# A change to a kernel

A Trainium2 kernel in raw Bass. Each change is traced through the code before it is run; then its result is given, and at the end why.

## The inputs

From the reference program:

~~~python
kernel_name = 'mk_prb_d1_jaxref_r8_c9dc63'
_drawn_inputs = setup_inputs
def setup_inputs(seed: int=0):
    np.random.seed(seed)
    _w = jnp.asarray
    def _L0_attn_setup():
        import jax, jax.numpy as jnp
        import numpy as np
        HEADS = 16
        SCALE = 8.0
        EPS = 1e-12
        def _l2norm(t):
            n = jnp.sqrt(jnp.sum(t * t, axis=-1, keepdims=True))
            return t / jnp.maximum(n, EPS)
        key = jax.random.key(seed)
        k0, k1, k2, k3, k4 = jax.random.split(key, 5)
        b, n, d = (1, 512, 128)
        w_scale = 1.0 / np.sqrt(d)
        return {'x': jax.random.normal(k0, (b, n, d), dtype=jnp.float32), 'Wq': jax.random.normal(k1, (d, d), dtype=jnp.float32) * w_scale, 'Wk': jax.random.normal(k2, (d, d), dtype=jnp.float32) * w_scale, 'Wv': jax.random.normal(k3, (d, d), dtype=jnp.float32) * w_scale, 'Wo': jax.random.normal(k4, (d, d), dtype=jnp.float32) * w_scale}
    _L0_attn_in = _L0_attn_setup()
    def _L0_ffn_setup():
        import jax, jax.numpy as jnp
        import numpy as np
        B, S, H, M, E, K = (4, 256, 128, 512, 8, 2)
        key = jax.random.key(seed)
        ks = jax.random.split(key, 6)
        x = jax.random.normal(ks[0], (B, S, H), dtype=jnp.float32)
        Wr = jax.random.normal(ks[1], (E, H), dtype=jnp.float32) * (1.0 / np.sqrt(H))
        W1 = jax.random.normal(ks[2], (E, M, H), dtype=jnp.float32) * np.sqrt(2.0 / (H + M))
        b1 = jax.random.normal(ks[3], (E, M), dtype=jnp.float32) * 1e-06
        W2 = jax.random.normal(ks[4], (E, H, M), dtype=jnp.float32) * np.sqrt(2.0 / (H + M))
        b2 = jax.random.normal(ks[5], (E, H), dtype=jnp.float32) * 1e-06
        return {'x': x, 'Wr': Wr, 'W1': W1, 'b1': b1, 'W2': W2, 'b2': b2}
    _L0_ffn_in = _L0_ffn_setup()
    _d = {'L0_attn_x': _L0_attn_in['x'], 'L0_attn_Wq': _L0_attn_in['Wq'], 'L0_attn_Wk': _L0_attn_in['Wk'], 'L0_attn_Wv': _L0_attn_in['Wv'], 'L0_attn_Wo': _L0_attn_in['Wo'], 'L0_ffn_Wr': _L0_ffn_in['Wr'], 'L0_ffn_W1': _L0_ffn_in['W1'], 'L0_ffn_b1': _L0_ffn_in['b1'], 'L0_ffn_W2': _L0_ffn_in['W2'], 'L0_ffn_b2': _L0_ffn_in['b2']}
    _x0 = _d['L0_attn_x']
    _d['L0_attn_x'] = jax.random.normal(jax.random.fold_in(jax.random.key(seed), 1), (16, 512, 128), dtype=_x0.dtype)
    del _x0
    return _d
def setup_inputs(seed=0):
    import zlib
    import numpy as np
    out = dict(_drawn_inputs(seed))
    spreads = {}
    factors = {}
    for name, (base, spread) in spreads.items():
        noise = np.random.default_rng([zlib.crc32(name.encode()), seed]).standard_normal(out[name].shape)
        drawn = base * np.exp(spread * noise) if base else spread * noise
        out[name] = jnp.asarray(drawn.astype(out[name].dtype))
    for name, factor in factors.items():
        out[name] = (out[name] * factor).astype(out[name].dtype)
    return out
~~~

## The kernel

This version passes the check below. Parts that the changes do not touch are left out, as marked.

~~~python
from contextlib import ExitStack
import concourse.bass as bass
from concourse import mybir
P = 128
ALU = mybir.AluOpType
ACT = mybir.ActivationFunctionType
AX = mybir.AxisListType
F32 = mybir.dt.float32
F16 = mybir.dt.float16
I32 = mybir.dt.int32
U16 = mybir.dt.uint16
def build(nc, x, Wq, Wk, Wv, Wo, Wr, W1, b1, W2_, b2, out):
    NB, N, D = x.shape
    E, M, _ = W1.shape
    H, DH = 16, D // 16
    TB = N // P
    T = NB * TB
    QH, NQ = 4, H // 4
# ... lines 19 to 36 left out
    UP = 64.0
    NQK = 2 * H
    WV0, WEND = E + 2 * D, E + 3 * D
    B1C, W2C, B2C = M, M + MC, 2 * M + MC
    WX = B2C + D
# ... lines 42 to 64 left out
    WV_PARTS = [(0, 0, QH), (QH * DH, 2 * QH, QH)]
    for o in range(2):
        for h in range(2):
            WV_PARTS.append(((2 * QH + QH * o + 2 * h) * DH, 2 * QH * o + QH + 2 * (1 - h), 2))
    def row_group(piece):
        return int(piece[3]) if piece[1] == "A" else int(piece[3]) ^ 2
    VW = 2 * DH + 2
    with ExitStack() as ctx:
        def sb(name, shape, dt=F32):
            return ctx.enter_context(nc.sbuf_tensor(name, shape, dt))
        def sem(name):
            return ctx.enter_context(nc.semaphore(name))
# ... lines 77 to 82 left out
        xn_rows = dram("xn_rows", [NB, N, 2 * D], U16)
        xn_cols = dram("xn_cols", [NB, D, N])
        slot_x = dram("slot_x", [SLOTS + E * FT, 2 * D], U16)
        slot_y = dram("slot_y", [SLOTS, D])
# ... lines 87 to 89 left out
        before = sb("before", [P, P], F16)
# ... lines 91 to 96 left out
        wo = sb("wo", [P, D])
        wexp = sb("wexp", [P, E, WX])
        b1n = sb("b1n", [E * MC, P])
        acc = sb("acc", [P, T, D])
# ... lines 101 to 106 left out
        xs = sb("xs", [P, 2, 2, TB, D])
# ... lines 108 to 111 left out
        xns = sb("xns", [P, 2, TB, D])
        xts = sb("xts", [P, 2, 2, N])
        logits = sb("logits", [P, T, E])
        norms = sb("norms", [P, T, NQK])
        vp = xts[:].rearrange("p a s n -> p (a s n)")[:, 0:2 * TB * H // 2 * VW].rearrange("p (a m x) -> p a m x", a=2, x=VW)
# ... lines 117 to 121 left out
        sq = flat_prob[:, 2 * M:2 * M + 4 * TB * 2 * D].rearrange("p (a s t c) -> p a s t c", a=2, s=2, t=TB)
        split = flat_prob[:, 12 * N:12 * N + 2 * TB * D].bitcast(U16)\
# ... lines 124 to 126 left out
        both = sb("both", [P, T, E], F16)
# ... lines 128 to 150 left out
        qn = sb("qn", [P, NQK, DH])
        dup = sb("dup", [P, TB, 2, H, 4 * DH], F16)
        qks = sb("qks", [P, 2, 2, NQ, N], F16)
        v = sb("v", [P, 2, TB * H, VW])
# ... lines 155 to 161 left out
        rows = sb("rows", [P, 2, TOPK, TB, D])
# ... lines 163 to 168 left out
        sums = flat_rows[:, 1024:1280].rearrange("p (s t h) -> p s t h", s=2, t=TB)
# ... lines 170 to 176 left out
        assert 2 * MC * FT + 2 * WX <= 3 * UW and D == P and NB * TB * E == 512
        psum = ctx.enter_context(nc.psum_tensor("psum", [P, 8, 512], F32))
        flat_psum = psum[:].rearrange("p a n -> p (a n)")
        score = [psum[:, 3 * s:3 * s + 3, :].rearrange("p a b -> p (a b)") for s in range(2)]
        ps_o, ps_out, ps_pc = psum[:, 6, :], psum[:, 7, :], psum[:, 7, :]
        ps_last = [ps_out, psum[:, 5, :]]
        ps_pick = psum[:, 7, 0:FFN_TILES]
        made = sem("made")
# ... lines 185 to 188 left out
        tr_done, xts_ready, joint_done, sq_ready, ss_ready = sems("tr_done xts_ready joint_done sq_ready ss_ready")
        norms_ready, halves, sel, selected = sems("norms_ready halves sel selected")
# ... lines 191 to 197 left out
        xt_in, proj_done, rn_done, qn_done, proj_evac = sems("xt_in proj_done rn_done qn_done proj_evac")
        hi_done, dup_done = sems("hi_done dup_done")
        qk_turned = [sem(f"qk_turned{t}") for t in range(TB)]
        scored, exp_done, masked, lo_done = sems("scored exp_done masked lo_done")
# ... lines 202 to 212 left out
        def known(i, value):
            return isinstance(i, int) and i == value
# ... lines 215 to 257 left out
        def _(sp):
# ... lines 259 to 285 left out
            sp.dma_start(wall[:, E:E + D], Wq).then_inc(w_in, 16)
            sp.dma_start(wall[:, E + D:WV0], Wk).then_inc(w_in, 16)
            load_x(1, 1)
            for first, head, heads in WV_PARTS:
                sp.dma_start(wall[:, WV0 + first:WV0 + first + heads * DH], Wv[:, head * DH:(head + heads) * DH])\
                    .then_inc(wv_in, 16)
            stage_a(sp, step)
            def load_xt(b):
                if some(TB * b):
                    sp.wait_ge(proj_done, TB * b)
# ... lines 296 to 300 left out
            b2_all = b2.rearrange("e d -> (e d)").rearrange("(a e d) -> a e d", a=1, e=E).broadcast_to([P, E, D])
            sp.dma_start(wexp[:, :, B2C:WX], b2_all).then_inc(b2_in, 16)
            for g in range(QH):
                for o in range(2):
                    for side, head in enumerate((2 * QH * o + g, 2 * QH * o + QH + (g ^ 2))):
                        r = 32 * g + 2 * DH * o + DH * side
                        sp.dma_start(wo[r:r + DH, :], Wo[DH * head:DH * (head + 1), :]).then_inc(wo_in, 16)
            sp.wait_ge(blank_made, 2)
            spare = slot_x[TOPK * T * P:SLOTS, :].rearrange("(p r) d -> p (r d)", p=P)
            sp.dma_start(spare, blank.bitcast(U16)[:, 0:2 * D * (SLOTS // P - TOPK * T)]).then_inc(spared, 16)
# ... lines 311 to 318 left out
            def turn_qk(b, i, par):
                t = tile_of(b, i)
                tiles, units = counted_by(sp, TB * b + i + 1), counted_by(sp, UN * (b - 1))
                sp.wait_ge(made, 1)
                sp.wait_ge(dup_done, tiles)
                if some(b - 1):
                    sp.wait_ge(scored, units)
                sp.wait_ge(made, 1)
                to = qks[:, par].rearrange("p s q n -> p (s q) n")[:, :, t * P:(t + 1) * P]
                sp.dma_start_transpose(to, dup[:, t].rearrange("p s h c -> p (s h c)")).then_inc(qk_turned[t], 16)
            for t in range(TB):
                turn_qk(0, t, 0)
            sp.wait_ge(norms_ready, NB)
# ... lines 332 to 355 left out
            def body(b, par, second=False, last=False):
# ... lines 357 to 367 left out
                else:
                    if not known(b, HALF):
                        count = counted_by(sp, MOVES * (b - 1))
                        sp.wait_ge(made, 1)
# ... lines 372 to 413 left out
        def _(pool):
# ... lines 415 to 425 left out
            pool.memset(ones[:], 1.0).then_inc(made, 1)
            pool.wait_ge(made, 1)
# ... lines 428 to 432 left out
            pool.affine_select(out=barred[:], in_=barred[:], compare_op=ALU.is_ge, fill=-60000.0, base=HP,
                               pattern=[[1, HP]], channel_multiplier=-1).then_inc(made, 1)
# ... lines 435 to 442 left out
            pool.memset(v[:, :, :, DH:DH + 1], 1.0)
# ... lines 444 to 448 left out
            pool.memset(cnt[:], 0.0).then_inc(made, 1)
# ... lines 450 to 457 left out
            def sum_squares(i, par):
# ... lines 459 to 461 left out
                for s in range(2):
                    b = 2 * i + s
                    src = sq[:, par, s].rearrange("p t (h d) -> p t h d", d=DH)
                    count = counted_by(pool, TB * (b + 1))
                    pool.wait_ge(made, 1)
                    pool.wait_ge(sq_ready, count)
                    if some(b):
                        count = counted_by(pool, b)
                        pool.wait_ge(ss_ready, count)
# ... lines 471 to 475 left out
                    if some(b - 1):
                        pool.wait_ge(norms_ready, b - 1)
                    pool.tensor_tensor(sums[:, s], quarter_sums[:, :, :, 0], quarter_sums[:, :, :, 1], ALU.add)\
                        .then_inc(ss_ready, 1)
# ... lines 480 to 490 left out
            pool.memset(vp[0:HP, :, :, DH:DH + 1], 1.0).then_inc(vp_made, 1)
# ... lines 492 to 499 left out
            def move(m, j, o, back, early=False):
                if o == 0:
# ... lines 502 to 504 left out
                    if back:
                        pool.tensor_copy(idx[:, j], slots[:, at(TB * m, TB), :]).then_inc(idx_ready, 1)
                        count = counted_by(pool, m + 1)
                        pool.wait_ge(made, 1)
                        pool.wait_ge(idx_ready, count)
                        count = counted_by(pool, MOVES * (m - 1))
                        pool.wait_ge(made, 1)
# ... lines 512 to 522 left out
            def exps_done(count):
                count = counted_by(pool, count)
                pool.wait_ge(made, 1)
# ... lines 526 to 544 left out
                for k in range(UN):
                    mask(b, k)
                    if known(b, 0) and k == 1:
                        pad_last_tiles()
                    if known(b, 0) and k == 5:
                        pool.wait_ge(routed, 1)
                        pool.wait_ge(padded, 16)
                    if not second and not known(b, 0):
                        send(b, k)
                        continue
                    order = [[BACKS.index(u)] if u in BACKS else [] for u in range(UN)]
                    if known(b, 0):
                        order = [[], [], [], [], [], [0], [1, 2], [3], [4, 5], [6], [7], []]
                    if last:
                        order = [[0, 1], [2, 3], [4, 5], [6, 7]] + [[]] * (UN - 4)
                    for o in order[k]:
                        move(b, par, o, second)
            def at_tile(k, phase):
                if phase == 0:
                    if some(k - 1):
                        count = counted_by(pool, k - 1)
                        pool.wait_ge(made, 1)
                        pool.wait_ge(y_done, count)
                elif phase == 3:
                    count = counted_by(pool, MC * (k + 1))
                    pool.wait_ge(made, 1)
                    pool.wait_ge(gelu_done, count)
                else:
                    count = counted_by(pool, 2 * k + phase)
                    pool.wait_ge(made, 1)
                    pool.wait_ge(hid_done, count)
            def paced(m, j, k, back):
                if back:
                    beats = ((0, 0), (0, 2), (1, 0), (1, 1), (2, 0), (2, 1), (2, 3), (3, 1)) if j == 0 else \
                        ((0, 2), (1, 0), (1, 2), (1, 3), (2, 1), (2, 3), (3, 0), (3, 2))
                else:
                    beats = (0, 0), (0, 1), (0, 3), (1, 0), (1, 2), (1, 3), (2, 1), (2, 2)
                for o in range(MOVES):
                    tile, phase = beats[o]
                    if some(k + tile + 1):
                        at_tile(k + tile, phase)
                    move(m, j, o, back, early=back)
            def between():
                for piece in range(SENT, MOVES * NB):
                    beats = (0, 0), (0, 2), (0, 3), (1, 1), (1, 3), (2, 0), (2, 2)
                    at_beat = piece - SENT - LEAD
                    if some(at_beat + 1):
                        tile, phase = beats[at_beat % 7]
                        at_tile(3 * (at_beat // 7) + tile, phase)
                    move(piece // MOVES, piece // MOVES % 2, piece % MOVES, False)
                for s in range(2):
                    pool.wait_ge(y_out[s], 16 * ((COVER + 1 - s) // 2))
                for j in range(2):
                    paced(j, j, RETURN0 + 3 * j, True)
                with pool.Fori(1, HALF // 2) as i:
                    for j in range(2):
                        paced(2 * i + j, j, 7 * i + 3 * j + RETURN0, True)
            attention(pool, body, between, each=True)
        @block.scalar
        def _(act):
            def deviation(i):
                for s in range(2):
                    act.wait_ge(mv_ready, 2 * i + s + 1)
                    act.activation(std[:, s], mv[:, s, :, 1], ACT.Sqrt).then_inc(std_ready, 1)
            def part_rows(i, s):
                act.wait_ge(xn_ready, 2 * i + s + 1)
                if some(16 * i):
                    act.wait_ge(rows_out[s], 16 * i)
                act.copy(split[:, s], whole[:, s]).then_inc(split_done, 1)
            def squares(i, par, s):
                for t in range(TB):
                    tile = TB * (2 * i + s) + t
                    if t == 0 and some(2 * i + s - 3):
                        act.wait_ge(ss_ready, 2 * i + s - 3)
                    act.wait_ge(joint_done, tile + 1)
                    act.activation(sq[:, par, s, t, :], psum[:, 2 + t, E:WV0], ACT.Square)
                    act.copy(logits[:, at(tile), :], psum[:, 2 + t, 0:E].rearrange("p (a e) -> p a e", a=1))\
                        .then_inc(sq_ready, 1)
            def roots(i):
                for s in range(2):
# ... lines 625 to 630 stand in the diff
                    if some(16 * j):
                        act.wait_ge(cols_out[par][s], 16 * j)
                        act.wait_ge(joint_done, TB * (2 * i + s - 3))
                    act.copy(xts[:, par, s], psum[:, s, :]).then_inc(xts_ready, 1)
                part_rows(i, 0)
                if not (known(i, 0) or known(i, 1) or known(i, 2)):
                    roots(i - 3)
                if not known(i, 0):
                    squares(i - 1, 1 - par, 0)
                if not known(i, NB // 2 - 1):
                    deviation(i + 1)
                part_rows(i, 1)
                if not known(i, 0):
                    squares(i - 1, 1 - par, 1)
                for k in range(2):
                    act.wait_ge(wtr_done, 2 * i + k + 1)
                    w = wexp[:, at(i), k * W2C:k * W2C + M]
                    act.copy(w, psum[:, 6 + k, :].rearrange("p (a m) -> p a m", a=1)).then_inc(wt_ready, 1)
            deviation(0)
            stage_a(act, step)
# ... lines 651 to 658 stand in the diff
                    sharing = [u for u in range(UN) if KEPT[u] == KEPT[k]]
                    if sharing[0] < k:
                        act.wait_ge(weighed, CN * b + LAST_USE[sharing[0]] + 1)
                    elif not known(b, 0):
                        act.wait_ge(weighed, CN * (b - 1) + LAST_USE[sharing[-1]] + 1)
                    act.activation(prob[:, KEPT[k], :], score[k % 2], ACT.Exp, scale=SCALE / UP ** 2)\
                        .then_inc(exp_done, 1)
            def gelus(k, s):
                for c in range(MC):
                    if c % 2 == 0:
                        act.wait_ge(hid_done, 2 * k + c // 2 + 1)
                    if c == 0:
                        if some(k - 1):
                            act.wait_ge(y_done, k - 1)
                    act.activation(hs[:, s, c, :], psum[:, 2 * s + c // 2, (c % 2) * FT:(c % 2 + 1) * FT],
                                   ACT.Gelu, bias=ws[:, s, B1C + c:B1C + c + 1]).then_inc(gelu_done, 1)
            def between():
                act.wait_ge(selected, T // ST)
                act.activation(gapx[:, 0, :], gap[:], ACT.Exp).then_inc(gap_exp, 1)
                expert_tiles(act, gelus)
            attention(act, body, between)
        @block.tensor
        def _(pe):
            pe.wait_ge(made, 2)
            def joint(i, par):
                for s in range(2):
                    pe.wait_ge(xts_ready, 2 * i + s + 1)
                    for t in range(TB):
                        tile = TB * (2 * i + s) + t
                        if some(tile - TB + 1):
                            pe.wait_ge(sq_ready, tile - TB + 1)
                        pe.matmul(psum[:, 2 + t, 0:WV0], xts[:, par, s, t * P:(t + 1) * P], wall[:, 0:WV0],
                                  start=True, stop=True).then_inc(joint_done, 1)
            def step(i, par, j):
                for s in range(2):
                    pe.wait_ge(xn_ready, 2 * i + s + 1)
                    if some(2 * i + s - 1):
                        pe.wait_ge(xts_ready, 2 * i + s - 1)
                    for t in range(TB):
                        mm = pe.transpose(psum[:, s, t * P:(t + 1) * P], xns[:, s, t, :], identf[:])
                    mm.then_inc(tr_done, 1)
                if known(i, 1):
                    pe.wait_ge(w_in, 48)
                if not known(i, 0):
                    joint(i - 1, 1 - par)
                pe.wait_ge(wn_in, 32 * (i + 1))
                if some(2 * i):
                    pe.wait_ge(wt_ready, 2 * i)
                for c in range(MC):
                    mm = pe.transpose(psum[:, 6, c * P:(c + 1) * P], w1n[:, c, :], identf[:])
                mm.then_inc(wtr_done, 1)
                for c in range(MC):
                    mm = pe.transpose(psum[:, 7, c * P:(c + 1) * P], w2n[:, c * P:(c + 1) * P], identf[:])
                mm.then_inc(wtr_done, 1)
            stage_a(pe, step)
            def project(b, i):
                t = tile_of(b, i)
                if i == 0:
                    pe.wait_ge(xt_in, 16 * (b + 1))
                if not known(b, 0):
                    if i == 0 and known(b, 1):
                        pe.wait_ge(ranks_read, 1)
                    if i == 0 and some(b - 2):
                        pe.wait_ge(added, b - 2)
                    pe.wait_ge(proj_evac, TB * b + i)
                bank = psum[:, t, :] if known(b, 0) else psum[:, 7, :]
                pe.matmul(bank[:, 0:3 * D], xt[:, t * P:(t + 1) * P], wall[:, E:WEND], start=True, stop=True)\
                    .then_inc(proj_done, 1)
            pairs = [v[:, i].rearrange("p (m j) x -> p m (j x)", j=2) for i in range(2)]
            def queries(ap, kt, first, cols):
                ap = ap[:, first:first + cols]
                return ap.rearrange("p (a c) -> p a c", c=HP)[:, ::-1, :] if kt == 2 else ap
            def scores(b, par, k):
                n = UN * b + k
                if k == 0:
                    for t in range(TB):
                        pe.wait_ge(qk_turned[t], 16 * (b + 1))
                if some(n - 1):
                    pe.wait_ge(exp_done, n - 1)
                s = score[k % 2]
# ... lines 739 to 761 left out
            def weigh(b, par, c):
                chunk = CHUNKS[c]
                o = int(chunk[0])
                if c == 0:
                    pe.wait_ge(proj_evac, TB * (b + 1))
# ... lines 767 to 770 left out
                if chunk[1] == "p":
                    pe.wait_ge(exp_done, UN * b + 2)
                    pe.wait_ge(vp_ready, b + 1)
                    for kt in range(TB):
                        for g in range(QH):
                            u, j = WHERE[f"p{g}"]
                            col = j * N + (TB * o + kt) * HP
                            mm = pe.matmul(ps_o[32 * g:32 * g + VW, kt * P:kt * P + HP],
                                           vp[:, par, kt * H // 2 + QH * o + g, :], prob[:, KEPT[u], col:col + HP],
                                           start=(kt == 0), stop=False,
                                           skip_group_check=True)
                else:
                    pe.wait_ge(masked, MN * b + MASKED[max(units_of(chunk))])
                    for i in range(2):
                        kt, col, first, cols = FULL[int(chunk[2])][i]
                        for g in range(QH):
                            u, j = WHERE[f"{chunk}{g}"]
                            odd = (DH + 1) * (chunk[1] == "B")
                            mm = pe.matmul(queries(ps_o[32 * g:32 * g + VW], kt, first, cols),
                                           pairs[par][:, kt * H // 2 + QH * o + g, odd:odd + VW],
# ... lines 791 to 794 left out
            def out_project(b, projected):
                pe.wait_ge(ot_ready, b + 1)
                pe.wait_ge(proj_evac, projected)
                for t in range(TB):
                    mm = pe.matmul(ps_out[:, t * D:(t + 1) * D], ot[:, t * P:(t + 1) * P], wo[:],
# ... lines 800 to 811 left out
            pe.transpose(psum[:, 5, 0:E * MC], b1n[:], identf[0:E * MC, 0:E * MC]).then_inc(btr_done, 1)
            pe.wait_ge(bt_ready, 1)
            pe.wait_ge(proj_evac, TB)
# ... lines 815 to 856 left out
            def body(b, par, second=False, last=False):
# ... lines 858 to 864 left out
                for k in range(UN):
# ... lines 866 to 887 left out
                    elif k == 8 and known(b, 1):
                        pe.wait_ge(pick_ready, 1)
                        pe.wait_ge(proj_evac, TB * (b + 2))
# ... lines 891 to 902 left out
            def between():
                for c in range(8, CN):
                    weigh(HALF - 1, 1, c)
                def hidden(k, s):
# ... lines 907 to 910 left out
                    for c in range(MC):
                        mm = pe.matmul(psum[:, 2 * s + c // 2, (c % 2) * FT:(c % 2 + 1) * FT],
# ... lines 913 to 915 left out
                def outputs(k, s):
# ... lines 917 to 920 left out
                    for j in range(FJ):
                        for c in range(MC):
                            mm = pe.matmul(psum[:, 4 + s, j * D:(j + 1) * D], hs[:, s, c, j * P:(j + 1) * P],
                                           ws[:, s, W2C + c * D:W2C + (c + 1) * D],
# ... lines 925 to 936 left out
            for h in range(2):
                pe.wait_ge(ot_ready, NB + h)
                for t in range(TB // 2 * h, TB // 2 * (h + 1)):
                    mm = pe.matmul(ps_last[h][:, t * D:(t + 1) * D], ot[:, t * P:(t + 1) * P], wo[:],
# ... lines 941 to 943 left out
        def _(dve):
# ... lines 945 to 947 left out
            def select(h, c):
# ... lines 949 to 951 left out
                if c == 0:
                    count = counted_by(dve, ST * (h + 1))
                    dve.wait_ge(made, 1)
# ... lines 955 to 970 left out
                    dve.scalar_tensor_tensor(out=spent[:], in0=hot[:, 0, tiles, :], scalar=-3.0e38, in1=src,
                                             op0=ALU.mult, op1=ALU.add).then_inc(sel, 1)
                else:
                    dve.tensor_tensor(both[:, tiles, :], hot[:, 0, tiles, :], hot[:, 1, tiles, :], ALU.add)
                    dve.tensor_tensor(gap[:, tiles], top[:, 1], top[:, 0], ALU.subtract).then_inc(selected, 1)
            def statistics(i, par, j):
                for s in range(2):
                    dve.wait_ge(xs_in[par][s], 16 * (j + 1))
                    if some(2 * i + s - 1):
                        dve.wait_ge(mv_ready, 2 * i + s - 1)
                    for t in range(TB):
                        ins = dve.bn_stats(bst[:, s, t, :], xs[:, par, s, t, :])
                    ins.then_inc(stats, 1)
                for s in range(2):
                    count = counted_by(dve, 2 * i + s + 1)
                    dve.wait_ge(made, 1)
                    dve.wait_ge(stats, count)
                    if some(2 * i + s - 1):
                        dve.wait_ge(xn_ready, 2 * i + s - 1)
                    for t in range(TB):
                        ins = dve.bn_aggr(mv[:, s, t, :], bst[:, s, t, :])
                    ins.then_inc(r_step, 1)
                for s in range(2):
                    dve.wait_ge(r_step, 2 * i + 2)
                    if some(2 * i + s - 1):
                        dve.wait_ge(std_ready, 2 * i + s - 1)
                    dve.tensor_scalar(mv[:, s, :, 1], mv[:, s, :, 1], LN_EPS, None, ALU.add).then_inc(mv_ready, 1)
            def normalise(i, par):
                for s in range(2):
                    dve.wait_ge(std_ready, 2 * i + s + 1)
                    if some(2 * i + s - 1):
                        dve.wait_ge(xn_ready, 2 * i + s - 1)
                    dve.reciprocal(rstd[:, s], std[:, s]).then_inc(rstd_ready, 1)
                    dve.wait_ge(rstd_ready, 2 * i + s + 1)
                    if some(2 * i + s - 1):
                        dve.wait_ge(tr_done, 2 * i + s - 1)
                    if some(2 * i + s - 1):
                        dve.wait_ge(split_done, 2 * i + s - 1)
                    for t in range(TB):
                        ins = dve.tensor_scalar(xns[:, s, t, :], xs[:, par, s, t, :], mv[:, s, t, 0:1],
                                                rstd[:, s, t:t + 1], ALU.subtract, ALU.mult)
                    ins.then_inc(xn_ready, 1)
            def step(i, par, j):
                normalise(i, par)
                if not known(i, NB // 2 - 1):
                    statistics(i + 1, 1 - par, j + par)
                if known(i, 3):
                    dve.wait_ge(made, 3)
                if par == 1 and not known(i, 1):
                    select(j - 1, 0)
                if par == 0 and not (known(i, 0) or known(i, 2)):
                    select(j - 2, 1)
            statistics(0, 0, 0)
            dve.wait_ge(made, 2)
            dve.tensor_reduce(mark[:, 0, :], identf[:].rearrange("p (j e) -> p e j", e=E), AX.X, ALU.add)\
                .then_inc(residue_ready, 1)
            dve.wait_ge(residue_ready, 1)
            dve.tensor_copy(residue[:], mark[:, 0, :]).then_inc(residue_ready, 1)
            stage_a(dve, step)
            steps = NB
            def next_step():
                nonlocal steps
                steps += 1
                return steps
            def scale_of(b, to):
                if some(TB * b) and not (isinstance(b, int) and b > HALF):
                    dve.wait_ge(qn_done, TB * b)
                dve.tensor_scalar(to, norms[:, at(TB * b, TB), :], NORM_EPS / UP, None, ALU.max).then_inc(rn_done, 1)
                dve.wait_ge(rn_done, 2 * b + 1)
                dve.reciprocal(to, to).then_inc(rn_done, 1)
            def unload(b, par, i, late=False):
                tile, t = TB * b + i, tile_of(b, i)
                if i == 0:
                    dve.wait_ge(rn_done, 2 * NB if late else 2 * b + 2)
                dve.wait_ge(proj_done, tile + 1)
                if some(tile):
                    dve.wait_ge(lo_done, tile)
                bank = psum[:, t, :] if known(b, 0) else psum[:, 7, :]
                scale = norms[:, at(TB * b + t), :].rearrange("p t (h a) -> p (t h) a", a=1) if late else \
                    rnb[:, t, :].rearrange("p (h a) -> p h a", a=1)
# ... lines 1051 to 1056 stand in the diff
                    dve.wait_ge(weighed, CN - 1 if t in (0, 3) else CN)
                to = v[:, par, t * H:(t + 1) * H, 0:DH].rearrange("p (m j) d -> p j m d", j=2)
                dve.tensor_copy(to, bank[:, 2 * D:3 * D].rearrange("p (j m d) -> p j m d", j=2, d=DH)).then_inc(proj_evac, 1)
            def halve(b, i):
                tile, t = TB * b + i, tile_of(b, i)
                dve.wait_ge(qn_done, tile + 1)
                if some(b):
                    dve.wait_ge(qk_turned[t], 16 * b)
                whole_qk = qn[:].rearrange("p (s h) d -> p s h d", s=2)
                dve.tensor_copy(dup[:, t, :, :, 0:DH], whole_qk).then_inc(hi_done, 1)
# ... lines 1067 to 1072 stand in the diff
                dve.tensor_copy(q_to[:, :, 1:3, :], q_to[:, :, ::-3, :])
                dve.tensor_copy(k_to[:, :, 1:3, :], k_to[:, :, ::3, :]).then_inc(dup_done, 1)
            def prepare(b, par, i, late=False):
                unload(b, par, i, late)
                halve(b, i)
            def share_values(b, par):
                if known(b, 0):
                    dve.wait_ge(vp_made, 3)
                dve.wait_ge(proj_evac, TB * (b + 1))
                first = v[0:HP, par].rearrange("p (m j) x -> p j m x", j=2)[:, 0, :, 0:DH]
                dve.tensor_copy(vp[0:HP, par, :, 0:DH], first)
                other = v[0:HP, par].rearrange("p (m j) x -> p j m x", j=2)[:, 1, :, 0:DH]
                dve.tensor_copy(vp[HP:P, par, :, DH + 1:2 * DH + 1], other).then_inc(vp_ready, 1)
            select(T // ST - 2, 1)
            dve.wait_ge(norms_ready, 1)
            scale_of(0, rnb[:])
            for t in range(TB):
                prepare(0, 0, t)
            dve.wait_ge(btr_done, 1)
            dve.tensor_copy(wexp[:, :, B1C:W2C], psum[:, 5, 0:E * MC].rearrange("p (e c) -> p e c", e=E))\
                .then_inc(bt_ready, 1)
            for c in range(TOPK):
                select(T // ST - 1, c)
            share_values(0, 0)
            dve.wait_ge(counted, 1)
            dve.tensor_copy(totals.rearrange("p c n -> p (c n)"), ps_o).then_inc(totals_read, 1)
            dve.wait_ge(counted, 2)
            def stepped(ins):
                ins.then_inc(r_step, 1)
                dve.wait_ge(r_step, next_step())
            stepped(dve.tensor_copy(counts[:], ps_o[:, 0:2 * E].rearrange("p (c e) -> p c e", c=2)))
            dve.sem_inc(counts_read, 1)
            dve.tensor_copy(cnti[:, 0], counts[:, 0])
            stepped(dve.tensor_scalar(cnti[:, 1:3], counts[:], float(FT - 1), None, ALU.add))
            stepped(dve.tensor_scalar(cnti[:], cnti[:], FSH, FSH, ALU.logical_shift_right, ALU.logical_shift_left))
            stepped(dve.tensor_copy(upto[:, 1:4], cnti[:]))
            sizes = cnt[:, 1, :, E:]
            stepped(dve.tensor_tensor(sizes, upto[:, 1:4], upto[:, 0:3], ALU.subtract))
            level, shift = 1, 1
            while shift < E:
                stepped(dve.tensor_tensor(cnt[:, level + 1, :, E:], cnt[:, level, :, E:],
                                          cnt[:, level, :, E - shift:2 * E - shift], ALU.add))
                level, shift = level + 1, 2 * shift
            running = cnt[:, level, :, E:]
            whole, part = running[:, 0, E - 1:E], running[:, 1, E - 1:E]
            dve.tensor_copy(ends[:, 0], running[:, 0])
            dve.tensor_scalar(ends[:, 1], running[:, 1], whole, None, ALU.add)
            stepped(dve.tensor_scalar(ends[:, 2], running[:, 2], whole, part, ALU.add, ALU.add))
            stepped(dve.tensor_tensor(begins[:], ends[:], sizes, ALU.subtract))
            stepped(dve.tensor_tensor(begins[:], begins[:], upto[:, 0:3], ALU.subtract))
            dve.tensor_tensor(jumps[:], begins[:, 1:3], begins[:, 0:2], ALU.subtract)
            stepped(dve.scalar_tensor_tensor(out=last_end[:], in0=sizes[:, 1:3], scalar=0.0, in1=ends[:, 1:3],
                                             op0=ALU.is_gt, op1=ALU.mult))
            stepped(dve.scalar_tensor_tensor(out=last_end[:, 0], in0=last_end[:, 0], scalar=float(FT), in1=last_end[:, 1],
                                             op0=ALU.max, op1=ALU.max))
            stepped(dve.tensor_tensor(last_end[:, 0], last_end[:, 0], ends[:, 0], ALU.max))
            stepped(dve.scalar_tensor_tensor(out=last_end[:, 0], in0=last_end[:, 0], scalar=1.0 / CHUNK, in1=my_chunk[:],
                                             op0=ALU.mult, op1=ALU.add))
            stepped(dve.tensor_tensor(last_end[:, 0], last_end[:, 0], my_expert[:], ALU.mult))
            with nc.allow_low_precision(reason="one number that isn't zero, and whole"):
                dve.tensor_reduce(pad_at[:], last_end[:, 0], AX.X, ALU.add).then_inc(pad_ready, 1)
            dve.wait_ge(placed, 1)
            dve.wait_ge(norms_ready, NB)
            ranks = ps_pc.rearrange("p (h t e) -> p h t e", h=2, e=E)
            ahead = logits[:].rearrange("p (h t) e -> p h t e", h=2)
            at_rank = place.rearrange("p (h t) e -> p h t e", h=2)
            def of_halves(ap):
                return ap.rearrange("p h (a e) -> p h a e", a=1).broadcast_to([P, 2, T // 2, E])
            dve.tensor_tensor(ahead, ranks, of_halves(upto[:, 1:3]), ALU.is_ge)
            stepped(dve.tensor_tensor(at_rank, ranks, of_halves(begins[:, 0:2]), ALU.add))
            dve.sem_inc(ranks_read, 1)
            stepped(dve.tensor_tensor(ahead, ahead, of_halves(jumps[:]), ALU.mult))
            stepped(dve.tensor_tensor(at_rank, at_rank, ahead, ALU.add))
            for c in range(TOPK):
                dve.tensor_tensor(mine, hot[:, c], place, ALU.mult).then_inc(r_step, 1)
                dve.wait_ge(r_step, next_step())
                with nc.allow_low_precision(reason="one number that isn't zero, and whole"):
                    dve.tensor_reduce(slots[:, :, c], mine, AX.X, ALU.add).then_inc(r_step, 1)
                dve.wait_ge(r_step, next_step())
            dve.sem_inc(routed, 1)
# ... lines 1153 to 1161 left out
            of_heads = by_block[:, :, 0:VW].rearrange("p j (x y) -> p j x y", x=2)[:, :, :, 0:DH]
            to_heads = divided.rearrange("p (j h x y) -> p h j x y", h=2, x=2, y=DH)
# ... lines 1164 to 1169 left out
            def divide(b, half):
                k = 2 * b + half
                dve.wait_ge(o_evac, k + 1)
                dve.reciprocal(rs[:], by_block[:, :, DH:VW:DH + 1]).then_inc(rs_done, 1)
# ... lines 1174 to 1176 left out
                dve.tensor_tensor(to_heads[:, half], of_heads,
                                  rs[:].rearrange("p j (x a) -> p j x a", a=1).broadcast_to([P, N // 32, 2, DH]),
# ... lines 1179 to 1190 left out
            def combine(m, j, part):
                for o in part:
                    c, t = o // TB, o % TB
                    if o == part[0]:
                        count = counted_by(dve, 8 * MOVES * (NB + m - j) + 16 * MOVES)
                        dve.wait_ge(made, 1)
                        dve.wait_ge(moved[j], count)
                    if c:
                        count = counted_by(dve, MOVES * m + o - TB + 1)
                        dve.wait_ge(made, 1)
# ... lines 1201 to 1205 left out
            def body(b, par, second=False, last=False):
# ... lines 1207 to 1236 left out
                if second and not known(b, HALF):
                    added_before = counted_by(dve, b)
                    dve.wait_ge(made, 1)
# ... lines 1240 to 1243 left out
            def between():
# ... lines 1245 to 1260 left out
                def copy_x(k, s):
                    landed = counted_by(dve, 8 * (k - s) + 16)
                    dve.wait_ge(made, 1)
# ... lines 1264 to 1267 left out
                def copy_y(k, s):
# ... lines 1269 to 1271 left out
                    bias = ws[:, s:s + 1, B2C:WX].broadcast_to([P, FJ, D])
                    dve.tensor_tensor(ys[:, s], psum[:, 4 + s, 0:FT].rearrange("p (j d) -> p j d", j=FJ), bias, ALU.add)\
# ... lines 1274 to 1312 left out
                for k in range(2 * (BACK0 // 2), FFN_TILES):
                    step(k, k % 2)
                    if k in free[:NB - HALF - 1]:
                        m = HALF + 1 + free.index(k)
                        scale_of(m, norms[:, TB * m:TB * (m + 1), :])
# ... lines 1318 to 1324 left out
            def finish(h):
# ... lines 1326 to 1332 left out
                dve.reciprocal(rs[:, blocks], by_block[:, blocks, DH:VW:DH + 1]).then_inc(rs_done, 1)
# ... lines 1334 to 1336 left out
                shares = rs[:, blocks].rearrange("p j (x a) -> p j x a", a=1).broadcast_to([P, N // 64, 2, DH])
# ... lines 1338 to 1372 left out
~~~

## The check

Each version is built for the chip and then run in the instruction-level simulator with its race detector on. The run must end, and the outputs must be finite and agree with the reference within bounds. A version can fail by a data race, a semaphore race, a deadlock, NaN or inf, wrong values, a read of memory that it has not written, or a refusal by the build. The simulator fills memory that was never written with NaN and refuses most reads of bytes that still belong to an earlier tile.

## Change 1, to the kernel above

~~~diff
--- before.py
+++ after.py
@@ -625,6 +625,10 @@
                     act.wait_ge(ss_ready, 2 * i + s + 1)
                     act.activation(norms[:, at(TB * (2 * i + s), TB), :], sums[:, s], ACT.Sqrt, scale=1.0 / UP ** 2)\
                         .then_inc(norms_ready, 1)
+            def root(b):
+                act.wait_ge(ss_ready, b + 1)
+                act.activation(norms[:, TB * b:TB * (b + 1), :], sums[:, b % 2], ACT.Sqrt, scale=1.0 / UP ** 2)\
+                    .then_inc(norms_ready, 1)
             def step(i, par, j):
                 for s in range(2):
                     act.wait_ge(tr_done, 2 * i + s + 1)
@@ -651,8 +655,22 @@
             roots(NB // 2 - 3)
             for s in range(2):
                 squares(NB // 2 - 1, 1, s)
-            for i in range(NB // 2 - 2, NB // 2):
-                roots(i)
+            def share_first(t):
+                act.wait_ge(proj_done, t + 1)
+                to = v[:, 0, t * H:(t + 1) * H, 0:DH].rearrange("p (m j) d -> p j m d", j=2)
+                act.copy(to, psum[:, t, 2 * D:3 * D].rearrange("p (j m d) -> p j m d", j=2, d=DH)).then_inc(proj_evac, 1)
+                act.wait_ge(lo_done, t + 1)
+                q_to = dup[:, t, 0].rearrange("p h (c d) -> p h c d", d=DH)
+                k_to = dup[:, t, 1].rearrange("p h (c d) -> p h c d", d=DH)
+                act.copy(q_to[:, :, 1:3, :], q_to[:, :, ::-3, :])
+                act.copy(k_to[:, :, 1:3, :], k_to[:, :, ::3, :]).then_inc(dup_done, 1)
+            act.wait_ge(made, 3)
+            for t in range(TB):
+                share_first(t)
+                if t < 2:
+                    root(NB - 4 + t)
+            for b in range(NB - 2, NB):
+                root(b)
             def body(b, par, second=False, last=False):
                 for k in range(UN):
                     act.wait_ge(scored, UN * b + k + 1)
@@ -1051,6 +1069,8 @@
                 scale = scale.broadcast_to([P, NQK, DH])
                 dve.tensor_tensor(qn[:], bank[:, 0:2 * D].rearrange("p (h d) -> p h d", d=DH), scale, ALU.mult)\
                     .then_inc(qn_done, 1)
+                if known(b, 0):
+                    return
                 if some(CN * (b - 2)):
                     dve.wait_ge(weighed, CN * (b - 2) + (CN - 1 if t in (0, 3) else CN))
                 elif known(b, 2):
@@ -1067,6 +1087,10 @@
                 dve.wait_ge(hi_done, tile + 1)
                 dve.tensor_tensor(dup[:, t, :, :, 3 * DH:4 * DH], whole_qk, dup[:, t, :, :, 0:DH], ALU.subtract)\
                     .then_inc(lo_done, 1)
+                if known(b, 0):
+                    return
+                if known(b, 1) and i == 0:
+                    dve.wait_ge(dup_done, TB)
                 dve.wait_ge(lo_done, tile + 1)
                 q_to = dup[:, t, 0].rearrange("p h (c d) -> p h c d", d=DH)
                 k_to = dup[:, t, 1].rearrange("p h (c d) -> p h c d", d=DH)
~~~

### Trace

**Step 1. Hunks in order.**
- Hunk 1: new `root(b)` on ScalarE. It reads `sums[:, b % 2]`, writes `norms`, waits `ss_ready`, increments `norms_ready`.
- Hunk 2: `roots(6)` and `roots(7)` go. New `share_first(t)` reads PSUM bank `t` columns 256:384, writes `v[:, 0]`, increments `proj_evac`, then fills `dup[:, t]` blocks 1:3 and increments `dup_done`. A wait on `made` 3 precedes it; `root(12)`, `root(13)` are interleaved, `root(14)`, `root(15)` follow.
- Hunk 3: `unload` returns early on VectorE for batch 0, so no `v` copy and no `proj_evac`.
- Hunk 4: `halve` returns early for batch 0 after `lo_done`; for batch 1, tile 0 it waits `dup_done` ≥ 4.

**Step 2. Counts of `norms_ready`.** NB is 16, H is 16, TB is 4. Before: `roots(5)` ends at b = 11, so `norms_ready` is 12; then i = 6, 7 gave b = 12..15. After: t = 0 gives `root(12)`, t = 1 gives `root(13)`, then 14 and 15. The wait is `ss_ready` ≥ 13, 14, 15, 16, as `roots` had it. The slot `b % 2` equals `s` of the old pair. The total is 16, which `dve.wait_ge(norms_ready, NB)` needs. Slots, order and totals agree.

**Step 3. Can the later roots deadlock?** Pool writes `sums` for b = 14 only after `norms_ready` ≥ 13, which now stands behind `share_first(0)`. That needs `proj_done` 1 and `lo_done` 1. `lo_done` 1 needs VectorE past `select(T // ST - 2, 1)`, `norms_ready` 1 and `scale_of(0, rnb[:])`, whose `rn_done` waits are its own. `project(0, 0)` prints only `xt_in` 16 as its wait. For b = 0 it does not wait on `proj_evac`. Later trips: `share_first(1)` needs `lo_done` 2; VectorE's `unload(0, ., 1)` waits `lo_done` 1, its own. `qk_turned` is not waited on there, since `some(b)` is false, nor is `dup_done`, since `halve` returns early for batch 0.

What remains is `xt_in`: SP's call of `load_xt(0)` is unprinted, as is where Pool makes `blank` relative to `sum_squares`. If that call followed `sp.wait_ge(blank_made, 2)` and `blank` followed the last sums, a cycle would exist. The printed lines show no such order; this stays a small residue.

**Step 4. Does `proj_evac` mix two incrementers?** ScalarE makes 1..4. VectorE's next comes from `unload(1, ., 0)`, which waits `proj_done` ≥ 5. The fifth projection on TensorE waits `pe.wait_ge(proj_evac, TB * b + i)`, which is 4. So all four ScalarE increments precede VectorE's first. Waits for 4, in `weigh(0)`, `share_values(0, 0)` and before the counting matmuls, can be met only by ScalarE's. The chain is tight.

**Step 5. Does `dup_done` mix?** SP waits `dup_done` ≥ t + 1 for batch 0: ScalarE's increments, in t order. VectorE's fifth is behind `dve.wait_ge(dup_done, TB)` at batch 1, i = 0. Moreover, hi writes of batch 1 wait `qk_turned[t]` ≥ 16, after the transpose has read `dup[:, t]`. Added wait: `dup_done` 4 needs `lo_done` 4 from batch 0, already issued by VectorE, so no cycle.

**Step 6. `dup` contents.** ScalarE waits `lo_done` ≥ t + 1. VectorE waited on `hi_done` before the lo subtraction, so block 0 and block 3 are both written. The sources `::-3` are blocks 3, 0 for q, and `::3` blocks 0, 3 for k; destination blocks 1, 2 are disjoint. The text equals the removed VectorE pair. The increment sits on the second copy, and the Trainium skill's PSUM page states that ScalarE's queue is strict FIFO, so the q copy goes before it. Three free dims in fp16 SBUF operands, no new alignment; float32 PSUM to float32 `v` is likewise an allowed ScalarE read.

**Step 7. `v` and its constants.** Pool's `pool.memset(v[:, :, :, DH:DH + 1], 1.0)` writes column 8, ScalarE columns 0:8. Zeros for columns 9:18 are unprinted. `made` ≥ 3 is awaited; VectorE's largest printed wait on `made` is also 3, and it writes `cnt` after it, so the `cnt` memset, which follows the `v` memset, is by that reading at or below 3. Reuse of `v[:, 0]` at batch 2 waits `weighed`, behind readers that waited `proj_evac` 4. The slice `t * H:(t + 1) * H` is rows 0:16, 16:32, 32:48, 48:64, four trips filling 64. No gap.

**Step 8. Tile numbering.** `share_first` pairs bank t with count t + 1; `unload` uses `tile_of(b, i)`, whose definition is left out. `turn_qk(0, t, 0)` likewise goes through it. If `tile_of(0, i)` were not i, the bank would be wrong; that it takes `b` suggests batch 0 may differ from the others, which proves nothing.

**Step 9. Does bank t survive VectorE's read?** Formerly `proj_evac` came from VectorE behind the `qn` product, so it covered both reads. Now it covers only ScalarE's. Who next writes banks 0..3? `scores(0, ., k)` writes `score[0]` (banks 0..2) and `score[1]` (3..5) after `qk_turned[t]` ≥ 16 for all t. That follows `dup_done`, then `lo_done`, then `qn_done`. So VectorE's read is complete before the overwrite. The printed users of `proj_evac` in between write bank 7 (`project(1, .)`) and bank 6 (`ps_o`). Some TensorE lines there are left out.

**Step 10. Two readers of one bank.** ScalarE reads columns 256:384 of bank t after `proj_done` t + 1; VectorE reads 0:256 of the same bank after the same count. For t = 0, 3 alike nothing orders these two before `lo_done`, which ScalarE awaits only after its PSUM copy. The columns are disjoint and both are reads, so no value depends on their order in memory terms. Yet the Trainium skill's PSUM page says that two engines on one bank and quadrant at once collide on the chip, reads against reads included. Whether the simulator's detector counts a read pair is not shown; the check names a bank conflict as a race. This is the real exposure.

**Step 11. Remaining aliasing.** `vp` overlays `xts`; `share_values(0, 0)` still waits `vp_made` 3 and `proj_evac` 4, the latter now covering ScalarE's `v`. `qn` is rewritten only after `lo_done` of the prior tile, and ScalarE never reads `qn`. Copy sits in every activation set, so mixing with `Sqrt` costs no correctness.

**Step 12. Weighing.** Semaphore ownership, values and buffer reuse close. The riskiest new access is ScalarE's read of `psum[:, t, 2 * D:3 * D]`: its writer is ordered by `act.wait_ge(proj_done, t + 1)`, and the next write by the `qk_turned` waits in `scores`. A bank conflict between the two unordered reads is the foremost possible failure, with a hang through the unseen `load_xt(0)` order behind it. A detector of memory races would ordinarily ignore two reads, so a pass is forecast, with moderate doubt.

Verdict before the run: it passes the check (chance of passing: 66 in 100).

### Result

The version failed with a data race.

~~~text
PsumBankConflict: PSUM bank conflict (core 0): Activation READ(psum) and the earlier DVE READ(psum) both use PSUM bank 0, partitions 0-31, and nothing orders them: the earlier instruction is DVE instruction #268 and engine Activation is only synchronized with DVE instructions through #252.
Prior Instruction I-8466 : DVE TensorTensor wait:S[proj_done]>=1 out=[dt.float32@qn_set:[[256, 128], [1, 256]]] in=[dt.float32@psum_set:[[4096, 128], [1, 256]], dt.float32@rnb_set:[[128, 128], [1, 32], [0, 8]]] op=AluOpType.mult  update:S[qn_done]++1
Current Instruction I-3135 : ACT TensorCopy wait:S[proj_done]>=1 out=[dt.float32@v_set:[[2304, 128], [18, 2], [36, 8], [1, 8]]] in=[dt.float32@psum_set+256:[[4096, 128], [1, 128]]]  update:S[proj_evac]++1
~~~

## Trying a fix

Step 10 found this fault: I-3135, `share_first(0)`'s copy from `psum`, and I-8466, the DVE `qn` product, share bank 0 after only `proj_done` 1. ScalarE must await `qn_done` t + 1 before each copy; the later `lo_done` wait is too late. Other printed reader pairs need no change.

~~~diff
--- before.py
+++ after.py
@@ -658,4 +658,5 @@
             def share_first(t):
                 act.wait_ge(proj_done, t + 1)
+                act.wait_ge(qn_done, t + 1)
                 to = v[:, 0, t * H:(t + 1) * H, 0:DH].rearrange("p (m j) d -> p j m d", j=2)
                 act.copy(to, psum[:, t, 2 * D:3 * D].rearrange("p (j m d) -> p j m d", j=2, d=DH)).then_inc(proj_evac, 1)
~~~

`qn_done` t + 1 comes from VectorE's read of the same tile, so the two engines take the bank in turn, and `proj_evac` again covers both reads. For batch 0 that product needs `lo_done` t at most, nothing behind ScalarE's copy, so no cycle arises. Later `qn_done` increments follow the counted ones. The remaining doubt is a fault hidden so far: the left-out `tile_of`, the column constants of `v`, or another bank user. Chance of passing: 85 in 100.

The patched version passed the check.

The pass confirms that `qn_done` t + 1 puts ScalarE's copy after VectorE's product; the patched version was not run on a chip. The patch cures the fault and keeps the split of work. It gives up only the overlap of the two reads of one bank. The forecast's "needs `lo_done` t at most" leaves out `unload`'s waits on `rn_done` and `proj_done`; neither stands behind a copy in `share_first`.

## Why change 1 failed

The deciding rule is on the Trainium skill's PSUM page: two engines may not use one bank and quadrant at once, reads and disjoint columns included. In the passing kernel above, VectorE made both reads itself, one after the other in its own queue. The page reports that overlapping ScalarE and VectorE reads raised `PSUM_COLLISION` on every execute and mostly returned wrong data; no run of this kernel on a chip is shown.

The trace in hindsight. Step 10 found the pair, the bank and the page's rule that reads against reads collide too, then left the detector's treatment open. Step 12 went wrong with "A detector of memory races would ordinarily ignore two reads": that was assumed, although the cited page counts two such reads as a collision on the chip. Step 10's "the check names a bank conflict as a race" is also false of the printed check, which lists a data race and a semaphore race but no bank conflict; it is the run's message that shows a read pair being counted.

Step 9's chain from `qn_done` to `scores` covers the later overwrite only, not this pair. Step 3's hang through `load_xt(0)` is not borne out: the failing run reached the first copy in `share_first`, and the patched version, which leaves the order around that call alone, passed. Step 8's doubt about `tile_of` is likewise answered by that pass.

Step 7 infers the order of the `v` memset from where `cnt` is cleared; `act.wait_ge(made, 3)` is the printed guard, and the pass bears it out in the simulator.

To carry over. When part of a PSUM bank's read-out moves to a second engine, check that a semaphore orders the two engines' reads of that bank and quadrant; a shared wait on the matmul does not, and disjoint columns or read-only access do not excuse it.
